# A change to a kernel

A Trainium2 kernel in raw Bass. Each change is traced through the code before it is run; then its result is given, and at the end why.

## The inputs

From the reference program:

~~~python
kernel_name = 'mk_adj_resnorm_d4_adj_r2_a13b54'
~~~

The reference program's inputs, by name, type and shape:

~~~text
x: float32 [4096, 128]
adj: float32 [4096, 4096]
L0_gnn_t: float32 [1]
L0_gnn_alpha: float32 [1]
L0_gnn_W: float32 [128, 128]
L0_gnn_b: float32 [128]
L1_gnn_W_msg: float32 [128, 128]
L1_gnn_b_msg: float32 [128]
L1_gnn_W_ih: float32 [384, 128]
L1_gnn_W_hh: float32 [384, 128]
L1_gnn_b_ih: float32 [384]
L1_gnn_b_hh: float32 [384]
L2_gnn_weight: float32 [128, 128]
L2_gnn_att_src: float32 [1, 4, 32]
L2_gnn_att_dst: float32 [1, 4, 32]
L2_gnn_bias: float32 [128]
L3_gnn_W: float32 [128, 128]
L3_gnn_B: float32 [128]
L3_gnn_mu: float32 [1]
L3_gnn_sigma: float32 [1]
~~~

## The kernel

This version passes the check below. Parts that the changes do not touch are left out, as marked.

~~~python
import concourse.bass as bass
from concourse import mybir
from contextlib import ExitStack
P = 128
N = 4096
F = 128
NT = N // P
CH = 512
NCH = N // CH
TPC = CH // P
TPB = 4
NBLK = NT // TPB
BW = TPB * CH
RING = 4
HEADS = 4
FO = F // HEADS
NTAU = 4
KEPT = NBLK // 2
EPS = 1e-5
CUTOFF = 0.5
TINY = 2.0 ** -60
W0T, WMT, WIT, WHT, W2T, W2N, W3N, WEND = 0, 128, 256, 640, 1024, 1152, 1280, 1408
C_BM, C_BI, C_BH, C_AD, C_AS, C_DG, CEND = 0, 1, 4, 7, 8, 9, 41
R_B0, R_B2, R_B3, R_AL, R_MU, R_SG, REND = 0, 128, 256, 384, 385, 386, 387
LN_EXP = "natural_log_exp_and_others"
HEAD_ORDER = (3, 2, 1, 0)
MASKED = 3
HALF = 2
ODD = NT // 2
FRESH = (0, 2, 4, 6)
STORED = (1, 3, 5, 7)
NF = len(FRESH)
NS = len(STORED)
NM = NCH * NF
PER_L0, PER_L1, PER_L2, PER_L3 = 23, 21, 15, 18
def half_masked(nt):
    return nt % 2 == 1
def block_order(c):
    return STORED[:3] + FRESH + STORED[3:] if c == 0 else tuple(range(NBLK))
def multiplied(c, b):
    return c * NBLK + block_order(c).index(b) + 1
def masked_squares(nt):
    return sum(1 + half_masked(i) for i in range(nt + 1))
def squares_before(nt):
    return masked_squares(nt - 1) if nt > 0 else -sum(1 + half_masked(i) for i in range(nt, 0))
class Order:
    def __init__(self, eng, sem):
        self.eng, self.sem, self.base, self.k = eng, sem, 0, 0
    def step(self, ins):
        ins.then_inc(self.sem, 1)
        self.k += 1
    def settle(self):
        self.eng.wait_ge(self.sem, self.base + self.k)
    def enter(self, c, first, per):
        self.start, self.per = self.base + self.k, per
        self.base, self.k = self.start + (c - first) * per, 0
    def leave(self, iterations):
        assert self.k == self.per, (self.k, self.per)
        self.base, self.k = self.start + iterations * self.per, 0
def gnn_layers_kernel(nc, adjT, adj, x_nat, x_T, wpack, cpack, rpack, out):
    fp32 = mybir.dt.float32
    ALU = mybir.AluOpType
    ACT = mybir.ActivationFunctionType
    ctx = ExitStack()
    with ctx:
        def sb(name, shape):
            return ctx.enter_context(nc.sbuf_tensor(name, shape, fp32))
        def sem(name):
            return ctx.enter_context(nc.semaphore(name))
        xa = sb("xa", [P, N])
        xb = sb("xb", [P, N])
        xt = sb("xt", [P, N])
        gat = sb("gat", [P, N])
        ring = sb("ring", [P, RING, TPB, CH])
        work = sb("work", [P, 2 * NTAU * HEADS * CH])
        tau = work[:, 0:NTAU * HEADS * CH].rearrange("p (b h q) -> p b h q", b=NTAU, h=HEADS)
        tau2 = work[:, NTAU * HEADS * CH:].rearrange("p (b h q) -> p b h q", b=NTAU, h=HEADS)
        rowacc = work[:, 0:BW]
        inv = work[:, :].rearrange("p (s w) -> p s w", s=NBLK)
        kr = work[:, 0:KEPT * BW].rearrange("p (s w) -> p s w", s=KEPT)
        ky = work[:, KEPT * BW:].rearrange("p (s w) -> p s w", s=KEPT)
        s_dram = nc.dram_tensor("s_kept", (NCH * NS, P, BW), fp32).ap()
# ... lines 83 to 86 left out
        bc = sb("bc", [P, REND])
# ... lines 88 to 95 left out
        oma, rmu, nk, br, bz, ksc, tinyc = (sc[:, i:i + 1] for i in range(7))
# ... lines 97 to 101 left out
        rows = sb("rows", [P, CH])
        agg = sb("agg", [P, CH])
        agg2 = sb("agg2", [P, CH])
        t0 = sb("t0", [P, CH])
# ... lines 106 to 108 left out
        pre = sb("pre", [P, CH])
        stage = sb("stage", [P, CH])
        stageT = sb("stageT", [P, CH])
        st = sb("st", [P, TPC, 6])
# ... lines 113 to 115 left out
        lg = sb("lg", [P, TPC])
        y0 = sb("y0", [P, TPC])
        n1 = sb("n1", [P, TPC])
        n2 = sb("n2", [P, TPC])
        rs = sb("rs", [P, TPC])
        nm = sb("nm", [P, TPC])
# ... lines 122 to 134 left out
        dv = pre[:, 0:TPC * 2 * FO].rearrange("p (t k) -> p t k", t=TPC)
        ps = ctx.enter_context(nc.psum_tensor("ps", [P, 8, CH], fp32))
        bank = [ps[:, i, :] for i in range(8)]
        l2_mv = bank[6][:, 0:2 * TPC].rearrange("p (t k) -> p t k", t=TPC)
        l2_ve, l2_n2 = (bank[6][:, 16 + i * TPC:16 + (i + 1) * TPC] for i in range(2))
        def tiles(ap):
            return ap.rearrange("p (t f) -> p t f", t=TPC)
        def by_head(ap):
            return ap.rearrange("p (a f) -> p a f", f=FO)
        def chunk(c):
            return bass.ds(c * CH, CH)
        def acc(c):
            return bank[0] if c % 2 else bank[7]
        def with_logits(t0, t1):
            return ps[:, 1:3, 0:2 * (F + 2 * HEADS)].rearrange("p b (t k) -> p b t k", t=2)[:, :, :, t0:t1]
        def sum_bank(c):
            return bank[4 + c % 2]
# ... lines 152 to 155 left out
        s_wp, s_cp, s_rp, s_xt, s_xt_rest = (sem("in_" + n) for n in ("weights", "columns", "rows", "xT", "xT_rest"))
        x_parts = (0, N // 8, N // 4, N // 2, N)
        s_xa = [sem(f"in_x_{i}") for i in range(RING)]
# ... lines 159 to 164 left out
            l0_xt_kept, l0_x_kept = (sem("l0_" + n) for n in (
                "block_multiplied", "block_summed", "rows_folded", "acc_taken", "mixed", "degree", "projected",
                "variance", "rstd_seed", "normed", "transposed", "xT_kept", "x_kept"))
        kp_cut, kp_seed, kp_inv, kp_s = (sem("kept_" + n) for n in ("cut", "seed", "inverse", "s"))
        kp_out = [sem(f"kept_stored_{j}") for j in range(KEPT)]
        kp_in = [sem(f"kept_loaded_{j}") for j in range(KEPT)]
        l1_mult, l1_acc_taken, l1_msg_ps, l1_msg, l1_rz, l1_n_ps, l1_gates, l1_npre, l1_n, l1_pre, l1_pre_tr, l1_var, \
            l1_seed, l1_norm, l1_tr, l1_xt, l1_xt_kept, l1_x_kept, l1_g_ps, l1_exps, l1_g = (
                sem("l1_" + n) for n in (
# ... lines 174 to 182 left out
            sem("l2_" + n) for n in ("denominators_read", "denominators_taken", "low_taken", "constants", "a_squared", "c_squared",
                                     "denominators_transposed", "denominators_inverted"))
        s_sel = sem("selections")
        l3_cut, l3_seed, l3_inv, l3_s, l3_mult, l3_acc_taken, l3_tr, l3_var, l3_rseed, l3_norm, l3_stored = (
            sem("l3_" + n) for n in ("cut", "seed", "inverse", "s", "block_multiplied", "acc_taken", "transposed",
                                     "variance", "rstd_seed", "normed", "stored"))
        def block_loaded(eng, layer, c, b):
            eng.wait_ge(blk_in[b % RING], 16 * (NBLK // RING * (layer * NCH + c) + b // RING + 1))
        block = ctx.enter_context(nc.Block())
        @block.sync
        def _(sp):
            def load(src, c, b):
                sp.dma_start(ring[:, b % RING, :, :].rearrange("p t q -> p (t q)"),
                             src[bass.ds(c * NBLK + b, 1)].rearrange("a p w -> (a p) w")).then_inc(blk_in[b % RING], 16)
            for b in range(RING):
                q = slice(x_parts[b], x_parts[b + 1])
                sp.dma_start(xa[:, q], x_nat[:, q]).then_inc(s_xa[b], 16)
                load(adjT, 0, b)
            sp.dma_start(rp[:, :], rpack).then_inc(s_rp, 16)
            sp.dma_start(cp[:, :], cpack).then_inc(s_cp, 16)
            sp.dma_start(wp[:, :], wpack).then_inc(s_wp, 16)
            def layer0(c, b):
                sp.wait_ge(l0_mult, c * NBLK + (b - RING + 1))
                sp.wait_ge(l0_sum, c * NBLK + (b - RING + 1))
                load(adjT, c, b)
            for b in range(RING, NBLK):
                layer0(0, b)
                if b == RING + 1:
                    sp.dma_start(xt[:, 0:2 * CH], x_T[:, 0:2 * CH]).then_inc(s_xt, 16)
            with sp.Fori(1, NCH) as c:
                for b in range(NBLK):
                    layer0(c, b)
            for b in range(RING):
                sp.wait_ge(l0_mult, NCH * NBLK - RING + b + 1)
                sp.wait_ge(l0_sum, NCH * NBLK - RING + b + 1)
                load(adjT, 0, b)
            def layer1(c, b):
                if b % 2:
                    sp.wait_ge(kp_cut, c * NBLK + (b - RING + 1))
                sp.wait_ge(l1_mult, c * NBLK + (b - RING + 1))
                load(adjT, c, b)
            for b in range(RING, NBLK):
# ... lines 225 to 241 left out
            def load_r(m):
                sp.dma_start(fresh(m), adjT[m // NF * NBLK + FRESH[m % NF]]).then_inc(blk_in[m % RING], 16)
            def load_s(c, b):
                sp.dma_start(inv[:, b, :], s_dram[c * NS + STORED.index(b)]).then_inc(kp_in[STORED.index(b)], 16)
            for m in range(RING - 1):
                sp.wait_ge(l2_mult, NCH * NT - (RING - 1 - m) * TPB)
                load_r(m)
            for j in range(KEPT):
                sp.wait_ge(kp_out[j], 16 * NCH)
            sp.wait_ge(l2_mult, NCH * NT - 2)
            load_s(0, 1)
            load_s(0, 5)
            sp.wait_ge(l2_mult, NCH * NT)
            for b in STORED:
                if b not in (1, 5):
                    load_s(0, b)
                if b == 3:
                    load_r(RING - 1)
            def store(c):
                sp.wait_ge(l3_norm, c + 1)
                sp.dma_start(out[:, c * CH:(c + 1) * CH], stage[:, :]).then_inc(l3_stored, 16)
            for c in range(NCH):
                for b in range(NBLK):
# ... lines 265 to 277 left out
        def _(pool):
            nc.gpsimd.memset(ones[:, :], 1.0).then_inc(s_ones, 1)
            nc.gpsimd.memset(ident[:, :], 0.0).then_inc(s_ident, 1)
            pool.wait_ge(s_ident, 1)
            nc.gpsimd.affine_select(out=ident[:, :], in_=ident[:, :], compare_op=ALU.not_equal, fill=1.0,
                                    base=0, pattern=[[-1, P]], channel_multiplier=1).then_inc(s_ident, 1)
            with pool.Fori(0, NCH) as c:
                pool.wait_ge(l1_norm, c + 1)
                nc.gpsimd.tensor_tensor(tiles(xa[:, chunk(c)]), tiles(stage[:, :]),
                                        bc[:, R_B2:R_B2 + F].unsqueeze(1).broadcast_to([P, TPC, F]), ALU.add)\
# ... lines 288 to 303 left out
        def _(pe):
            mm = nc.tensor.matmul
            def transpose(dst, src_, done):
                for t in range(TPC):
                    last = nc.tensor.transpose(dst[:, t * P:(t + 1) * P], src_[:, t * P:(t + 1) * P], ident[:, :])
                last.then_inc(done, 1)
            def setup():
                pe.wait_ge(s_rp, 16)
                pe.wait_ge(s_ones, 1)
                mm(bank[1][:, 0:REND], ones[0:1, :], rp[0:1, :], start=True, stop=True).then_inc(s_bc_ps, 1)
                pe.wait_ge(s_wp, 16)
                pe.wait_ge(s_att, 1)
                mm(bank[2], wp[:, W2N:W2N + F], attd[:, :, :].rearrange("p h m -> p (h m)"), start=True, stop=True)
                mm(bank[3][:, 0:2 * HEADS], wp[:, W2N:W2N + F], atts[:, :], start=True, stop=True).then_inc(s_wd_ps, 1)
                pe.wait_ge(s_ident, 2)
            def products(to, x, b, done):
                for t in range(TPB):
                    jt = b * TPB + t
                    last = mm(to, x[:, jt * P:(jt + 1) * P], ring[:, b % RING, t, :],
                              start=(jt == 0), stop=(jt == NT - 1))
                last.then_inc(done, 1)
            def l0_degree(c):
                pe.wait_ge(l0_fold, c + 1)
                for t in range(TPC):
                    last = mm(bank[2][:, t:t + 1], rows[:, t * P:(t + 1) * P], ones[:, 0:1], start=True, stop=True)
                last.then_inc(l0_deg, 1)
            def l0_project(c):
                pe.wait_ge(l0_mixed, c + 1)
                for t in range(TPC):
                    last = mm(bank[1][:, t * P:(t + 1) * P], agg2[:, t * P:(t + 1) * P], wp[:, W0T:W0T + F],
                              start=True, stop=True)
                last.then_inc(l0_proj, 1)
            def l0_transpose(c, first):
                if not first:
                    pe.wait_ge(l0_xt_kept, c)
                pe.wait_ge(l0_norm, c + 1)
                transpose(bank[3], xb[:, c * CH:(c + 1) * CH], l0_tr)
            def l0_chunk(c, tail, first_tail=False):
                for b in range(NBLK):
                    if tail and b == 0:
                        l0_degree(c - 1)
                    block_loaded(pe, 0, c, b)
                    if tail and b == 0:
                        pe.wait_ge(l0_acc_taken, c)
                    if not tail and b < RING:
                        pe.wait_ge(s_xa[b], 16)
                    products(bank[0], xa, b, l0_mult)
                    if not tail and b == RING + 1:
                        setup()
                    if tail and b == 0:
                        l0_project(c - 1)
                    if tail and b == 4:
                        l0_transpose(c - 1, first_tail)
            l0_chunk(0, tail=False)
            pe.wait_ge(s_bc, 1)
# ... lines 359 to 385 left out
            def l1_attend(c):
                pe.wait_ge(l1_xt, c + 1)
                wide = F + 2 * HEADS
                for t in range(TPC):
                    last = mm(bank[1 + t // 2][:, t % 2 * wide:(t % 2 + 1) * wide],
                              xt[:, c * CH + t * P:c * CH + (t + 1) * P], w2s, start=True, stop=True)
                last.then_inc(l1_g_ps, 1)
            def l1_chunk(c, tail, first=False, first_tail=False):
                for b in range(NBLK):
                    if first and b == 0:
                        l0_degree(NCH - 1)
                        pe.wait_ge(l0_norm, NCH - 1)
                    if first and b == NBLK - 1:
                        pe.wait_ge(l0_norm, NCH)
                    block_loaded(pe, 1, c, b)
                    products(acc(c), xb, b, l1_mult)
                    if first and b == 0:
                        l0_project(NCH - 1)
                    if first and b == 3:
                        l0_transpose(NCH - 1, False)
                    if tail and b == 0:
                        l1_message(c - 1, first_tail)
                    if tail and b == 1:
                        l1_products(c - 1)
                    if tail and b == 3:
                        l1_transpose_residual(c - 1)
                    if tail and b == 6:
                        l1_transpose(c - 1)
                if tail:
                    l1_attend(c - 1)
# ... lines 416 to 432 left out
            def l2_tail_low(c):
                pe.wait_ge(l2_acc_taken, c + 1)
                for t in range(TPC):
                    at, q = t * (2 * FO + 2 * HEADS), slice(t * P, (t + 1) * P)
                    mm(bank[6][:, at:at + 2 * FO], low[:, q], sel_n, start=True, stop=True)
                    last = mm(bank[6][:, at + 2 * FO:at + 2 * FO + 2 * HEADS], agg2[:, q], sel_d,
                              start=True, stop=True)
                last.then_inc(l2_den_tr, 1)
            def l2_tail_numerators(c):
                pe.wait_ge(l2_rden, 2 * c + 2)
                transpose(bank[6], agg, l2_tail_tr)
            def l2_transpose(c):
                pe.wait_ge(l2_norm, c + 1)
                transpose(bank[6], stage, l2_tr)
            def l2_project(c):
                pe.wait_ge(l2_xt, c + 1)
                for t in range(TPC):
                    last = mm(bank[6][:, t * P:(t + 1) * P], stageT[:, t * P:(t + 1) * P], wp[:, W3N:W3N + F],
                              start=True, stop=True)
                last.then_inc(l2_h_ps, 1)
# ... lines 453 to 534 left out
            def l3_block(c, b):
                order = block_order(c)
                if b in FRESH:
                    pe.wait_ge(l3_s, c * NF + FRESH.index(b) + 1)
                else:
                    pe.wait_ge(kp_in[STORED.index(b)], 16 * (c + 1))
                for t in range(TPB):
                    jt = b * TPB + t
                    last = mm(sum_bank(c), xt[:, jt * P:(jt + 1) * P], inv[:, b, t * CH:(t + 1) * CH],
                              start=(b == order[0] and t == 0), stop=(b == order[-1] and t == TPB - 1))
                last.then_inc(l3_mult, 1)
            l2_tail_low(NCH - 1)
            pe.wait_ge(l2_h, NCH - 1)
            l3_block(0, 1)
            l2_tail_numerators(NCH - 1)
            l3_block(0, 3)
            l3_block(0, 5)
            l3_block(0, 0)
            l2_transpose(NCH - 1)
            l3_block(0, 2)
            l2_project(NCH - 1)
            for b in block_order(0)[5:-1]:
                l3_block(0, b)
            pe.wait_ge(l2_h, NCH)
            l3_block(0, block_order(0)[-1])
            for c in range(1, NCH):
                for b in block_order(c):
                    l3_block(c, b)
# ... lines 563 to 566 left out
        def _(act):
            o = Order(act, act_order)
            fn = nc.scalar.activation
            act.preload_act_table_set(LN_EXP)
            act.wait_ge(s_bc_ps, 1)
            fn(bc[:, :], bank[1][:, 0:REND], ACT.Copy).then_inc(s_bc, 1)
            act.wait_ge(s_wd_ps, 1)
            fn(wd[:, :, :].rearrange("p h m -> p (h m)"), bank[2], ACT.Copy).then_inc(s_wd, 1)
            fn(ws, bank[3][:, 0:2 * HEADS], ACT.Copy).then_inc(s_wd, 1)
            act.dma_start(xt[:, 2 * CH:], x_T[:, 2 * CH:]).then_inc(s_xt_rest, 16)
            act.wait_ge(s_consts, 1)
            act.wait_ge(s_dt, 1)
# ... lines 579 to 585 left out
            def rstd_seed(c, var, seed):
                act.wait_ge(var, c + 1)
                o.step(fn(lg[:, :], ve[:, :], ACT.Ln))
                o.settle()
                fn(y0[:, :], lg[:, :], ACT.Exp, scale=-0.5).then_inc(seed, 1)
            def l0_take(c, first=False):
                act.wait_ge(l0_mult, (c + 1) * NBLK)
                if not first:
                    act.wait_ge(l0_mixed, c)
                fn(agg[:, :], bank[0], ACT.Copy, scale=bc[:, R_AL:R_AL + 1]).then_inc(l0_acc_taken, 1)
            def l0_keep_xt(c):
                act.wait_ge(l0_tr, c + 1)
                fn(xt[:, chunk(c)], bank[3], ACT.Copy).then_inc(l0_xt_kept, 1)
            l0_take(0, first=True)
            rstd_seed(0, l0_var, l0_seed)
            l0_keep_xt(0)
            with act.Fori(1, NCH - 1) as c:
                o.enter(c, 1, 1)
                l0_take(c)
                rstd_seed(c, l0_var, l0_seed)
                l0_keep_xt(c)
            o.leave(NCH - 2)
            def kept_seed(c, j, fresh=False):
                act.wait_ge(kp_cut, c * NBLK + 2 * (j + 1))
                if not fresh:
                    act.wait_ge(kp_out[j], c * 16)
                o.step(fn(ky[:, j, :], kr[:, j, :], ACT.Ln, bias=tinyc))
                o.settle()
                fn(ky[:, j, :], ky[:, j, :], ACT.Exp, scale=-1.0).then_inc(kp_seed, 1)
# ... lines 615 to 620 left out
            def kept_sense(c, j):
                kept_square(c, j)
                kept_exp(c, j)
            def kept_store(c, j):
                act.wait_ge(kp_s, c * KEPT + (j + 1))
                act.dma_start(s_dram[bass.ds(c * NS + j, 1)].rearrange("a p w -> (a p) w"), ky[:, j, :])\
                    .then_inc(kp_out[j], 16)
# ... lines 628 to 657 left out
            def l1_chunk(c, first_tail=False):
                l1_take(c - 1)
                if not first_tail:
                    l1_exp(c - 2)
                kept_sense(c - 1, 2)
                l1_relu(c - 1)
                kept_seed(c, 0)
                kept_store(c - 1, 2)
                kept_sense(c - 1, 3)
                l1_gate(c - 1)
                kept_square(c, 0)
                kept_store(c - 1, 3)
                l1_candidate(c - 1)
                kept_seed(c, 1)
                kept_exp(c, 0)
                rstd_seed(c - 1, l1_var, l1_seed)
                kept_seed(c, 2)
                kept_store(c, 0)
                kept_sense(c, 1)
                l1_keep_xt(c - 1)
                kept_seed(c, 3)
                kept_store(c, 1)
            l0_take(NCH - 1)
            kept_seed(0, 0, fresh=True)
            rstd_seed(NCH - 1, l0_var, l0_seed)
            kept_seed(0, 1, fresh=True)
            l0_keep_xt(NCH - 1)
            kept_sense(0, 0)
            kept_seed(0, 2, fresh=True)
            kept_store(0, 0)
            kept_sense(0, 1)
            kept_seed(0, 3, fresh=True)
            kept_store(0, 1)
            l1_chunk(1, first_tail=True)
            for c in range(2, NCH):
# ... lines 693 to 831 left out
        def _(dve):
            o = Order(dve, dve_order)
            v = nc.vector
            def step(ins):
                o.step(ins)
            def then(ins):
                o.step(ins)
                o.settle()
            def setup():
                then(v.memset(attd[:, :, :], 0.0))
                step(v.memset(atts[:, :], 0.0))
                then(v.memset(tinyc, TINY))
                dve.wait_ge(s_cp, 16)
                dve.wait_ge(s_ones, 1)
                for h in range(HEADS):
                    q = slice(h * FO, (h + 1) * FO)
                    step(v.tensor_scalar(attd[q, h, :], ones[q, :], cp[q, C_AD:C_AD + 1], None, ALU.mult))
                    step(v.tensor_copy(atts[q, h:h + 1], cp[q, C_AS:C_AS + 1]))
                    step(v.tensor_copy(atts[q, HEADS + h:HEADS + h + 1], cp[q, C_AD:C_AD + 1]))
                o.settle()
                step(v.tensor_tensor(br, cp[:, C_BI:C_BI + 1], cp[:, C_BH:C_BH + 1], ALU.add))
                v.tensor_tensor(bz, cp[:, C_BI + 1:C_BI + 2], cp[:, C_BH + 1:C_BH + 2], ALU.add).then_inc(s_att, 1)
                dve.wait_ge(s_bc, 1)
                step(v.tensor_scalar(oma, bc[:, R_AL:R_AL + 1], -1.0, 1.0, ALU.mult, ALU.add))
                step(v.reciprocal(rmu, bc[:, R_MU:R_MU + 1]))
                then(v.tensor_tensor(ksc, bc[:, R_SG:R_SG + 1], bc[:, R_SG:R_SG + 1], ALU.mult))
                then(v.tensor_scalar(ksc, ksc, -2.0, None, ALU.mult))
                v.reciprocal(nk, ksc).then_inc(s_consts, 1)
                dia = cp[:, C_DG:C_DG + NT]
                v.scalar_tensor_tensor(out=dtmp[:, 0, :], in0=dia, scalar=CUTOFF, in1=dia, op0=ALU.is_lt,
                                       op1=ALU.mult).then_inc(s_dt, 1)
                dve.wait_ge(s_dt, 1)
                dve.wait_ge(s_dy0, 1)
                then(v.tensor_tensor(dtmp[:, 2, :], dtmp[:, 0, :], dtmp[:, 1, :], ALU.mult))
                v.scalar_tensor_tensor(out=dtmp[:, 1, :], in0=dtmp[:, 2, :], scalar=2.0, in1=dtmp[:, 1, :],
                                       op0=ALU.subtract, op1=ALU.mult).then_inc(s_dy1, 1)
                dve.wait_ge(s_dsig, 1)
                v.tensor_scalar(sdg[:, :], dtmp[:, 1, :], -1.0, None, ALU.mult).then_inc(s_sdg, 1)
            def variance(src, done):
                for t in range(TPC):
                    step(v.bn_stats(st[:, t, :], src[:, t * P:(t + 1) * P]))
                o.settle()
                me, qe, mo, qo = (st[:, :, i] for i in (1, 2, 4, 5))
                dif, dif2, q = (mv[:, i, :] for i in (1, 2, 3))
                step(v.tensor_tensor(msum, me, mo, ALU.add))
                step(v.tensor_tensor(q, qe, qo, ALU.add))
                then(v.tensor_tensor(dif, me, mo, ALU.subtract))
                step(v.tensor_scalar(q, q, 1.0 / F, EPS, ALU.mult, ALU.add))
                then(v.scalar_tensor_tensor(out=dif2, in0=dif, scalar=0.25, in1=dif, op0=ALU.mult, op1=ALU.mult))
                v.tensor_tensor(ve[:, :], q, dif2, ALU.add).then_inc(done, 1)
# ... lines 882 to 894 left out
            def normalise(src, done, to=stage):
                for t in range(TPC):
                    last = v.tensor_scalar(to[:, t * P:(t + 1) * P], src[:, t * P:(t + 1) * P],
                                           rs[:, t:t + 1], nm[:, t:t + 1], ALU.mult, ALU.add)
                last.then_inc(done, 1)
            def l0_mix(c):
                dve.wait_ge(l0_acc_taken, c + 1)
                v.scalar_tensor_tensor(out=agg2[:, :], in0=xt[:, chunk(c)], scalar=oma, in1=agg[:, :],
                                       op0=ALU.mult, op1=ALU.add).then_inc(l0_mixed, 1)
            def l0_residual(c):
                d0, d1, d2, d3 = (dg[:, i, :] for i in range(4))
                dve.wait_ge(l0_deg, c + 1)
                then(v.tensor_scalar(d0, bank[2][:, 0:TPC], bc[:, R_AL:R_AL + 1], oma, ALU.mult, ALU.add))
                then(v.scalar_tensor_tensor(out=d1, in0=d0, scalar=0.0, in1=d0, op0=ALU.is_equal, op1=ALU.add))
                then(v.reciprocal(d2, d1))
                then(v.scalar_tensor_tensor(out=d3, in0=d0, scalar=0.0, in1=d2, op0=ALU.not_equal, op1=ALU.mult))
                dve.wait_ge(l0_proj, c + 1)
                for t in range(TPC):
                    step(v.scalar_tensor_tensor(out=t0[:, t * P:(t + 1) * P], in0=bank[1][:, t * P:(t + 1) * P],
                                                scalar=d3[:, t:t + 1], in1=bc[:, R_B0:R_B0 + F],
                                                op0=ALU.mult, op1=ALU.add))
                o.settle()
                then(v.scalar_tensor_tensor(out=pre[:, :], in0=t0[:, :], scalar=0.0, in1=xa[:, chunk(c)],
                                            op0=ALU.max, op1=ALU.add))
                variance(pre, l0_var)
            def l0_finish(c, first=False):
                rstd(l0_seed, c)
                normalise(pre, l0_norm, xb[:, chunk(c)])
            def l0_chunk(c, tail, first_tail=False):
                for b in range(NBLK):
                    block_loaded(dve, 0, c, b)
                    src = ring[:, b % RING, :, :].rearrange("p t q -> p (t q)")
                    if b == 0:
                        if tail:
                            dve.wait_ge(l0_fold, c)
                        v.tensor_copy(rowacc, src).then_inc(l0_sum, 1)
                    else:
                        dve.wait_ge(l0_sum, c * NBLK + b)
                        v.tensor_tensor(rowacc, rowacc, src, ALU.add).then_inc(l0_sum, 1)
                    if not tail and b == RING + 1:
                        setup()
                    if tail and b == 0:
                        l0_mix(c - 1)
                    if tail and b == 1:
                        l0_residual(c - 1)
                    if tail and b == 3:
                        l0_finish(c - 1, first_tail)
                dve.wait_ge(l0_sum, (c + 1) * NBLK)
                then(v.tensor_tensor(rowacc[:, 0:2 * CH], rowacc[:, 0:2 * CH], rowacc[:, 2 * CH:4 * CH], ALU.add))
                v.tensor_tensor(rows[:, :], rowacc[:, 0:CH], rowacc[:, CH:2 * CH], ALU.add).then_inc(l0_fold, 1)
            l0_chunk(0, tail=False)
            dve.wait_ge(s_xt, 16)
            for i in range(RING):
                dve.wait_ge(s_xa[i], 16)
            l0_chunk(1, tail=True, first_tail=True)
            dve.wait_ge(s_xt_rest, 16)
            with dve.Fori(2, NCH) as c:
                o.enter(c, 2, PER_L0)
                l0_chunk(c, tail=True)
            o.leave(NCH - 2)
            def l1_argument(c):
                dve.wait_ge(l1_gates, 2 * c + 1)
                dve.wait_ge(l1_n_ps, c + 1)
                then(v.scalar_tensor_tensor(out=pre[:, :], in0=bank[5], scalar=cp[:, C_BH + 2:C_BH + 3], in1=t1[:, :],
                                            op0=ALU.add, op1=ALU.mult))
                v.tensor_tensor(agg2[:, :], pre[:, :], bank[4], ALU.add).then_inc(l1_npre, 1)
# ... lines 961 to 985 left out
            def kept_cut(c, j, fresh=False):
                block_loaded(dve, 1, c, 2 * j + 1)
                if not fresh:
                    dve.wait_ge(kp_inv, c * KEPT + (j - KEPT + 1))
                a = ring[:, (2 * j + 1) % RING, :, :].rearrange("p t q -> p (t q)")
                v.scalar_tensor_tensor(out=kr[:, j, :], in0=a, scalar=CUTOFF, in1=a, op0=ALU.is_lt,
                                       op1=ALU.mult).then_inc(kp_cut, NBLK // KEPT)
            def kept_refine(c, j):
                dve.wait_ge(kp_seed, c * KEPT + (j + 1))
                then(v.tensor_tensor(kr[:, j, :], kr[:, j, :], ky[:, j, :], ALU.mult))
                v.scalar_tensor_tensor(out=ky[:, j, :], in0=kr[:, j, :], scalar=2.0, in1=ky[:, j, :],
                                       op0=ALU.subtract, op1=ALU.mult).then_inc(kp_inv, 1)
            def l1_chunk(c, kept=True, first_tail=False):
                if kept:
                    kept_cut(c, 0)
                if not first_tail:
                    l1_attend(c - 2)
                kept_refine(c - 1, 3)
                if kept:
                    kept_refine(c, 0)
                    kept_cut(c, 1)
                l1_argument(c - 1)
                l1_residual(c - 1)
                if kept:
                    kept_cut(c, 2)
                l1_variance(c - 1)
                if kept:
                    kept_refine(c, 1)
                l1_finish(c - 1, first_tail)
                if kept:
                    kept_cut(c, 3)
                    kept_refine(c, 2)
# ... lines 1018 to 1024 left out
                                 ident[:, MASKED * FO + 2:MASKED * FO + 3], ALU.add))
            v.tensor_copy(sel_d[:, HEADS + MASKED:HEADS + MASKED + 1],
                          ident[:, MASKED * FO + 1:MASKED * FO + 2]).then_inc(s_sel, 1)
            dve.wait_ge(l0_fold, NCH)
            kept_cut(0, 0, fresh=True)
            l0_mix(NCH - 1)
            l0_residual(NCH - 1)
            l0_finish(NCH - 1)
            kept_cut(0, 1, fresh=True)
            kept_refine(0, 0)
            kept_cut(0, 2, fresh=True)
# ... lines 1036 to 1207 left out
_INS = ['adjT', 'adj', 'x_nat', 'x_T', 'wpack', 'cpack', 'rpack']
def kernel(**inputs):
# ... lines 1210 to 1232 left out
    for name in _INS:
        v = _np.ascontiguousarray(arrays[name])
        dram[f"in_{name}_dram"] = v
        args.append(nc.dram_tensor(f"in_{name}_dram", v.shape, _mybir.dt.from_np(v.dtype), kind="ExternalInput").ap())
    args.append(nc.dram_tensor("out_0_dram", (P, N), _mybir.dt.from_np(_np.dtype('float32')), kind="ExternalOutput").ap())
# ... lines 1238 to 1241 left out
~~~

## The check

Each version is built for the chip and then run in the instruction-level simulator with its race detector on. The run must end, and the outputs must be finite and agree with the reference within bounds. A version can fail by a data race, a semaphore race, a deadlock, NaN or inf, wrong values, a read of memory that it has not written, or a refusal by the build. The simulator fills memory that was never written with NaN and refuses most reads of bytes that still belong to an earlier tile.

## Change 1, to the kernel above

~~~diff
--- before.py
+++ after.py
@@ -27,8 +27,9 @@
 MASKED = 3
 HALF = 2
 ODD = NT // 2
-FRESH = (0, 2, 4, 6)
-STORED = (1, 3, 5, 7)
+FRESH = (0, 2, 6)
+STORED = (1, 3, 5, 7, 4)
+EARLY = 4
 NF = len(FRESH)
 NS = len(STORED)
 NM = NCH * NF
@@ -36,7 +37,7 @@
 def half_masked(nt):
     return nt % 2 == 1
 def block_order(c):
-    return STORED[:3] + FRESH + STORED[3:] if c == 0 else tuple(range(NBLK))
+    return (1, 3, 5, 4, 0, 2, 6, 7) if c == 0 else tuple(range(NBLK))
 def multiplied(c, b):
     return c * NBLK + block_order(c).index(b) + 1
 def masked_squares(nt):
@@ -75,7 +76,7 @@
         work = sb("work", [P, 2 * NTAU * HEADS * CH])
         tau = work[:, 0:NTAU * HEADS * CH].rearrange("p (b h q) -> p b h q", b=NTAU, h=HEADS)
         tau2 = work[:, NTAU * HEADS * CH:].rearrange("p (b h q) -> p b h q", b=NTAU, h=HEADS)
-        rowacc = work[:, 0:BW]
+        total = work[:, BW:2 * BW]
         inv = work[:, :].rearrange("p (s w) -> p s w", s=NBLK)
         kr = work[:, 0:KEPT * BW].rearrange("p (s w) -> p s w", s=KEPT)
         ky = work[:, KEPT * BW:].rearrange("p (s w) -> p s w", s=KEPT)
@@ -135,6 +136,10 @@
         dv = pre[:, 0:TPC * 2 * FO].rearrange("p (t k) -> p t k", t=TPC)
         ps = ctx.enter_context(nc.psum_tensor("ps", [P, 8, CH], fp32))
         bank = [ps[:, i, :] for i in range(8)]
+        rowacc = ps[:, 4:8, :].rearrange("p a q -> p (a q)")
+        kr_e, ky_e = kr[:, KEPT - 1, :], ky[:, KEPT - 1, :]
+        l0_mv = bank[2][:, 64:64 + 2 * TPC].rearrange("p (t k) -> p t k", t=TPC)
+        l0_ve, l0_n2, l0_d = (bank[2][:, 80 + i * TPC:80 + (i + 1) * TPC] for i in range(3))
         l2_mv = bank[6][:, 0:2 * TPC].rearrange("p (t k) -> p t k", t=TPC)
         l2_ve, l2_n2 = (bank[6][:, 16 + i * TPC:16 + (i + 1) * TPC] for i in range(2))
         def tiles(ap):
@@ -144,7 +149,7 @@
         def chunk(c):
             return bass.ds(c * CH, CH)
         def acc(c):
-            return bank[0] if c % 2 else bank[7]
+            return bank[7] if c % 2 else bank[0]
         def with_logits(t0, t1):
             return ps[:, 1:3, 0:2 * (F + 2 * HEADS)].rearrange("p b (t k) -> p b t k", t=2)[:, :, :, t0:t1]
         def sum_bank(c):
@@ -167,7 +172,7 @@
                 "variance", "rstd_seed", "normed", "transposed", "xT_kept", "x_kept"))
         kp_cut, kp_seed, kp_inv, kp_s = (sem("kept_" + n) for n in ("cut", "seed", "inverse", "s"))
         kp_out = [sem(f"kept_stored_{j}") for j in range(KEPT)]
-        kp_in = [sem(f"kept_loaded_{j}") for j in range(KEPT)]
+        kp_in = [sem(f"kept_loaded_{j}") for j in range(NS)]
         l1_mult, l1_acc_taken, l1_msg_ps, l1_msg, l1_rz, l1_n_ps, l1_gates, l1_npre, l1_n, l1_pre, l1_pre_tr, l1_var, \
             l1_seed, l1_norm, l1_tr, l1_xt, l1_xt_kept, l1_x_kept, l1_g_ps, l1_exps, l1_g = (
                 sem("l1_" + n) for n in (
@@ -183,6 +188,9 @@
             sem("l2_" + n) for n in ("denominators_read", "denominators_taken", "low_taken", "constants", "a_squared", "c_squared",
                                      "denominators_transposed", "denominators_inverted"))
         s_sel = sem("selections")
+        l0_copied, l0_sum_g, l0_added, l0_half, l0_rstd = (
+            sem("l0_" + n) for n in ("block_copied", "blocks_summed_pool", "pool_sum_added", "rows_half", "rstd"))
+        e_cut, e_seed, e_inv, e_s, e_out = (sem("early_" + n) for n in ("cut", "seed", "inverse", "s", "stored"))
         l3_cut, l3_seed, l3_inv, l3_s, l3_mult, l3_acc_taken, l3_tr, l3_var, l3_rseed, l3_norm, l3_stored = (
             sem("l3_" + n) for n in ("cut", "seed", "inverse", "s", "block_multiplied", "acc_taken", "transposed",
                                      "variance", "rstd_seed", "normed", "stored"))
@@ -201,21 +209,21 @@
             sp.dma_start(rp[:, :], rpack).then_inc(s_rp, 16)
             sp.dma_start(cp[:, :], cpack).then_inc(s_cp, 16)
             sp.dma_start(wp[:, :], wpack).then_inc(s_wp, 16)
-            def layer0(c, b):
-                sp.wait_ge(l0_mult, c * NBLK + (b - RING + 1))
-                sp.wait_ge(l0_sum, c * NBLK + (b - RING + 1))
-                load(adjT, c, b)
-            for b in range(RING, NBLK):
-                layer0(0, b)
-                if b == RING + 1:
+            def summed(c, b):
+                if b in (2, 3, 5):
+                    sp.wait_ge(l0_sum_g, 2 * c + (2 if b == 5 else 1))
+                elif b == 0:
+                    sp.wait_ge(l0_copied, c + 1)
+                else:
+                    sp.wait_ge(l0_sum, 4 * c + {1: 1, 4: 2, 6: 3, 7: 4}[b])
+                if b == EARLY:
+                    sp.wait_ge(e_cut, c + 1)
+            for k in range(RING, NCH * NBLK + RING):
+                sp.wait_ge(l0_mult, k - RING + 1)
+                summed((k - RING) // NBLK, (k - RING) % NBLK)
+                load(adjT, k // NBLK % NCH, k % NBLK)
+                if k == RING + 1:
                     sp.dma_start(xt[:, 0:2 * CH], x_T[:, 0:2 * CH]).then_inc(s_xt, 16)
-            with sp.Fori(1, NCH) as c:
-                for b in range(NBLK):
-                    layer0(c, b)
-            for b in range(RING):
-                sp.wait_ge(l0_mult, NCH * NBLK - RING + b + 1)
-                sp.wait_ge(l0_sum, NCH * NBLK - RING + b + 1)
-                load(adjT, 0, b)
             def layer1(c, b):
                 if b % 2:
                     sp.wait_ge(kp_cut, c * NBLK + (b - RING + 1))
@@ -248,15 +256,15 @@
                 load_r(m)
             for j in range(KEPT):
                 sp.wait_ge(kp_out[j], 16 * NCH)
+            sp.wait_ge(e_out, 16 * NCH)
             sp.wait_ge(l2_mult, NCH * NT - 2)
             load_s(0, 1)
             load_s(0, 5)
+            load_s(0, 4)
             sp.wait_ge(l2_mult, NCH * NT)
-            for b in STORED:
-                if b not in (1, 5):
-                    load_s(0, b)
-                if b == 3:
-                    load_r(RING - 1)
+            load_s(0, 3)
+            load_r(RING - 1)
+            load_s(0, 7)
             def store(c):
                 sp.wait_ge(l3_norm, c + 1)
                 sp.dma_start(out[:, c * CH:(c + 1) * CH], stage[:, :]).then_inc(l3_stored, 16)
@@ -281,6 +289,24 @@
             pool.wait_ge(s_ident, 1)
             nc.gpsimd.affine_select(out=ident[:, :], in_=ident[:, :], compare_op=ALU.not_equal, fill=1.0,
                                     base=0, pattern=[[-1, P]], channel_multiplier=1).then_inc(s_ident, 1)
+            add = nc.gpsimd.tensor_tensor
+            def flat(slot):
+                return ring[:, slot, :, :].rearrange("p t q -> p (t q)")
+            for c in range(NCH):
+                block_loaded(pool, 0, c, 2)
+                block_loaded(pool, 0, c, 3)
+                if c > 0:
+                    pool.wait_ge(l0_fold, c)
+                add(total, flat(2), flat(3), ALU.add).then_inc(l0_sum_g, 1)
+                block_loaded(pool, 0, c, 5)
+                pool.wait_ge(l0_sum_g, 2 * c + 1)
+                add(total, total, flat(1), ALU.add).then_inc(l0_sum_g, 1)
+                pool.wait_ge(l0_sum, 4 * (c + 1))
+                add(total[:, 0:2 * CH], total[:, 0:2 * CH], total[:, 2 * CH:4 * CH], ALU.add).then_inc(l0_half, 1)
+                pool.wait_ge(l0_half, c + 1)
+                if c > 0:
+                    pool.wait_ge(l0_deg, c)
+                add(rows[:, :], total[:, 0:CH], total[:, CH:2 * CH], ALU.add).then_inc(l0_fold, 1)
             with pool.Fori(0, NCH) as c:
                 pool.wait_ge(l1_norm, c + 1)
                 nc.gpsimd.tensor_tensor(tiles(xa[:, chunk(c)]), tiles(stage[:, :]),
@@ -340,8 +366,6 @@
                 transpose(bank[3], xb[:, c * CH:(c + 1) * CH], l0_tr)
             def l0_chunk(c, tail, first_tail=False):
                 for b in range(NBLK):
-                    if tail and b == 0:
-                        l0_degree(c - 1)
                     block_loaded(pe, 0, c, b)
                     if tail and b == 0:
                         pe.wait_ge(l0_acc_taken, c)
@@ -352,6 +376,8 @@
                         setup()
                     if tail and b == 0:
                         l0_project(c - 1)
+                    if tail and b == 1:
+                        l0_degree(c - 1)
                     if tail and b == 4:
                         l0_transpose(c - 1, first_tail)
             l0_chunk(0, tail=False)
@@ -393,14 +419,16 @@
             def l1_chunk(c, tail, first=False, first_tail=False):
                 for b in range(NBLK):
                     if first and b == 0:
-                        l0_degree(NCH - 1)
                         pe.wait_ge(l0_norm, NCH - 1)
+                        pe.wait_ge(l0_acc_taken, NCH)
                     if first and b == NBLK - 1:
                         pe.wait_ge(l0_norm, NCH)
                     block_loaded(pe, 1, c, b)
                     products(acc(c), xb, b, l1_mult)
                     if first and b == 0:
                         l0_project(NCH - 1)
+                    if first and b == 1:
+                        l0_degree(NCH - 1)
                     if first and b == 3:
                         l0_transpose(NCH - 1, False)
                     if tail and b == 0:
@@ -545,18 +573,16 @@
                 last.then_inc(l3_mult, 1)
             l2_tail_low(NCH - 1)
             pe.wait_ge(l2_h, NCH - 1)
-            l3_block(0, 1)
-            l2_tail_numerators(NCH - 1)
-            l3_block(0, 3)
-            l3_block(0, 5)
-            l3_block(0, 0)
-            l2_transpose(NCH - 1)
-            l3_block(0, 2)
-            l2_project(NCH - 1)
-            for b in block_order(0)[5:-1]:
+            for i, b in enumerate(block_order(0)):
+                if i == NBLK - 1:
+                    pe.wait_ge(l2_h, NCH)
                 l3_block(0, b)
-            pe.wait_ge(l2_h, NCH)
-            l3_block(0, block_order(0)[-1])
+                if i == 0:
+                    l2_tail_numerators(NCH - 1)
+                if i == 3:
+                    l2_transpose(NCH - 1)
+                if i == 4:
+                    l2_project(NCH - 1)
             for c in range(1, NCH):
                 for b in block_order(c):
                     l3_block(c, b)
@@ -568,6 +594,12 @@
             o = Order(act, act_order)
             fn = nc.scalar.activation
             act.preload_act_table_set(LN_EXP)
+            def l0_copy(c):
+                block_loaded(act, 0, c, 0)
+                if c > 0:
+                    act.wait_ge(l0_sum, 4 * c)
+                fn(rowacc, ring[:, 0, :, :].rearrange("p t q -> p (t q)"), ACT.Copy).then_inc(l0_copied, 1)
+            l0_copy(0)
             act.wait_ge(s_bc_ps, 1)
             fn(bc[:, :], bank[1][:, 0:REND], ACT.Copy).then_inc(s_bc, 1)
             act.wait_ge(s_wd_ps, 1)
@@ -592,19 +624,48 @@
                 act.wait_ge(l0_mult, (c + 1) * NBLK)
                 if not first:
                     act.wait_ge(l0_mixed, c)
-                fn(agg[:, :], bank[0], ACT.Copy, scale=bc[:, R_AL:R_AL + 1]).then_inc(l0_acc_taken, 1)
+                fn(bank[3], bank[0], ACT.Copy, scale=bc[:, R_AL:R_AL + 1]).then_inc(l0_acc_taken, 1)
+            def l0_rstd_seed(c):
+                act.wait_ge(l0_var, c + 1)
+                o.step(fn(lg[:, :], l0_ve, ACT.Ln))
+                o.settle()
+                o.step(fn(y0[:, :], lg[:, :], ACT.Exp, scale=-0.5))
+                o.settle()
+                fn(n1[:, :], y0[:, :], ACT.Square).then_inc(l0_seed, 1)
+            def l0_normalise(c):
+                act.wait_ge(l0_rstd, c + 1)
+                for t in range(TPC):
+                    last = fn(xb[:, c * CH + t * P:c * CH + (t + 1) * P], pre[:, t * P:(t + 1) * P], ACT.Identity,
+                              scale=rs[:, t:t + 1], bias=nm[:, t:t + 1])
+                last.then_inc(l0_norm, 1)
+            def early_seed(c):
+                act.wait_ge(e_cut, c + 1)
+                if c > 0:
+                    act.wait_ge(e_out, 16 * c)
+                o.step(fn(ky_e, kr_e, ACT.Ln, bias=tinyc))
+                o.settle()
+                fn(ky_e, ky_e, ACT.Exp, scale=-1.0).then_inc(e_seed, 1)
+            def early_sense(c):
+                act.wait_ge(e_inv, c + 1)
+                o.step(fn(ky_e, ky_e, ACT.Square, bias=rmu))
+                o.settle()
+                fn(ky_e, ky_e, ACT.Exp, scale=nk).then_inc(e_s, 1)
+            def early_store(c):
+                act.wait_ge(e_s, c + 1)
+                act.dma_start(s_dram[c * NS + STORED.index(EARLY)], ky_e).then_inc(e_out, 16)
             def l0_keep_xt(c):
                 act.wait_ge(l0_tr, c + 1)
                 fn(xt[:, chunk(c)], bank[3], ACT.Copy).then_inc(l0_xt_kept, 1)
-            l0_take(0, first=True)
-            rstd_seed(0, l0_var, l0_seed)
-            l0_keep_xt(0)
-            with act.Fori(1, NCH - 1) as c:
-                o.enter(c, 1, 1)
-                l0_take(c)
-                rstd_seed(c, l0_var, l0_seed)
-                l0_keep_xt(c)
-            o.leave(NCH - 2)
+            early_seed(0)
+            for c in range(1, NCH):
+                l0_take(c - 1, first=c == 1)
+                l0_copy(c)
+                early_sense(c - 1)
+                l0_rstd_seed(c - 1)
+                early_store(c - 1)
+                l0_normalise(c - 1)
+                l0_keep_xt(c - 1)
+                early_seed(c)
             def kept_seed(c, j, fresh=False):
                 act.wait_ge(kp_cut, c * NBLK + 2 * (j + 1))
                 if not fresh:
@@ -679,13 +740,17 @@
                 kept_store(c, 1)
             l0_take(NCH - 1)
             kept_seed(0, 0, fresh=True)
-            rstd_seed(NCH - 1, l0_var, l0_seed)
+            early_sense(NCH - 1)
+            early_store(NCH - 1)
+            l0_rstd_seed(NCH - 1)
+            l0_normalise(NCH - 1)
             kept_seed(0, 1, fresh=True)
             l0_keep_xt(NCH - 1)
             kept_sense(0, 0)
             kept_seed(0, 2, fresh=True)
             kept_store(0, 0)
             kept_sense(0, 1)
+            act.wait_ge(e_out, 16 * NCH)
             kept_seed(0, 3, fresh=True)
             kept_store(0, 1)
             l1_chunk(1, first_tail=True)
@@ -899,59 +964,84 @@
                 last.then_inc(done, 1)
             def l0_mix(c):
                 dve.wait_ge(l0_acc_taken, c + 1)
-                v.scalar_tensor_tensor(out=agg2[:, :], in0=xt[:, chunk(c)], scalar=oma, in1=agg[:, :],
+                v.scalar_tensor_tensor(out=agg2[:, :], in0=xt[:, c * CH:(c + 1) * CH], scalar=oma, in1=bank[3],
                                        op0=ALU.mult, op1=ALU.add).then_inc(l0_mixed, 1)
             def l0_residual(c):
                 d0, d1, d2, d3 = (dg[:, i, :] for i in range(4))
                 dve.wait_ge(l0_deg, c + 1)
-                then(v.tensor_scalar(d0, bank[2][:, 0:TPC], bc[:, R_AL:R_AL + 1], oma, ALU.mult, ALU.add))
-                then(v.scalar_tensor_tensor(out=d1, in0=d0, scalar=0.0, in1=d0, op0=ALU.is_equal, op1=ALU.add))
+                step(v.tensor_scalar(d0, bank[2][:, 0:TPC], bc[:, R_AL:R_AL + 1], oma, ALU.mult, ALU.add))
+                then(v.tensor_scalar(l0_d, bank[2][:, 0:TPC], bc[:, R_AL:R_AL + 1], oma, ALU.mult, ALU.add))
+                then(v.scalar_tensor_tensor(out=d1, in0=l0_d, scalar=0.0, in1=d0, op0=ALU.is_equal, op1=ALU.add))
                 then(v.reciprocal(d2, d1))
-                then(v.scalar_tensor_tensor(out=d3, in0=d0, scalar=0.0, in1=d2, op0=ALU.not_equal, op1=ALU.mult))
+                then(v.scalar_tensor_tensor(out=d3, in0=l0_d, scalar=0.0, in1=d2, op0=ALU.not_equal, op1=ALU.mult))
                 dve.wait_ge(l0_proj, c + 1)
                 for t in range(TPC):
-                    step(v.scalar_tensor_tensor(out=t0[:, t * P:(t + 1) * P], in0=bank[1][:, t * P:(t + 1) * P],
+                    step(v.scalar_tensor_tensor(out=bank[1][:, t * P:(t + 1) * P], in0=bank[1][:, t * P:(t + 1) * P],
                                                 scalar=d3[:, t:t + 1], in1=bc[:, R_B0:R_B0 + F],
                                                 op0=ALU.mult, op1=ALU.add))
                 o.settle()
-                then(v.scalar_tensor_tensor(out=pre[:, :], in0=t0[:, :], scalar=0.0, in1=xa[:, chunk(c)],
+                then(v.scalar_tensor_tensor(out=pre[:, :], in0=bank[1], scalar=0.0, in1=xa[:, c * CH:(c + 1) * CH],
                                             op0=ALU.max, op1=ALU.add))
-                variance(pre, l0_var)
-            def l0_finish(c, first=False):
-                rstd(l0_seed, c)
-                normalise(pre, l0_norm, xb[:, chunk(c)])
-            def l0_chunk(c, tail, first_tail=False):
-                for b in range(NBLK):
-                    block_loaded(dve, 0, c, b)
-                    src = ring[:, b % RING, :, :].rearrange("p t q -> p (t q)")
-                    if b == 0:
-                        if tail:
-                            dve.wait_ge(l0_fold, c)
-                        v.tensor_copy(rowacc, src).then_inc(l0_sum, 1)
-                    else:
-                        dve.wait_ge(l0_sum, c * NBLK + b)
-                        v.tensor_tensor(rowacc, rowacc, src, ALU.add).then_inc(l0_sum, 1)
-                    if not tail and b == RING + 1:
-                        setup()
-                    if tail and b == 0:
-                        l0_mix(c - 1)
-                    if tail and b == 1:
-                        l0_residual(c - 1)
-                    if tail and b == 3:
-                        l0_finish(c - 1, first_tail)
-                dve.wait_ge(l0_sum, (c + 1) * NBLK)
-                then(v.tensor_tensor(rowacc[:, 0:2 * CH], rowacc[:, 0:2 * CH], rowacc[:, 2 * CH:4 * CH], ALU.add))
-                v.tensor_tensor(rows[:, :], rowacc[:, 0:CH], rowacc[:, CH:2 * CH], ALU.add).then_inc(l0_fold, 1)
-            l0_chunk(0, tail=False)
-            dve.wait_ge(s_xt, 16)
-            for i in range(RING):
-                dve.wait_ge(s_xa[i], 16)
-            l0_chunk(1, tail=True, first_tail=True)
-            dve.wait_ge(s_xt_rest, 16)
-            with dve.Fori(2, NCH) as c:
-                o.enter(c, 2, PER_L0)
-                l0_chunk(c, tail=True)
-            o.leave(NCH - 2)
+                for t in range(TPC):
+                    step(v.bn_stats(st[:, t, :], pre[:, t * P:(t + 1) * P]))
+                o.settle()
+                for t in range(TPC):
+                    step(v.bn_aggr(l0_mv[:, t, :], st[:, t, :]))
+                o.settle()
+                v.tensor_scalar(l0_ve, l0_mv[:, :, 1], EPS, None, ALU.add).then_inc(l0_var, 1)
+            def l0_scale(c):
+                dve.wait_ge(l0_seed, c + 1)
+                then(v.scalar_tensor_tensor(out=l0_n2, in0=n1[:, :], scalar=-0.5, in1=l0_ve,
+                                            op0=ALU.mult, op1=ALU.mult))
+                then(v.scalar_tensor_tensor(out=rs[:, :], in0=l0_n2, scalar=1.5, in1=y0[:, :],
+                                            op0=ALU.add, op1=ALU.mult))
+                v.scalar_tensor_tensor(out=nm[:, :], in0=l0_mv[:, :, 0], scalar=-1.0, in1=rs[:, :],
+                                       op0=ALU.mult, op1=ALU.mult).then_inc(l0_rstd, 1)
+            def l0_add(c, b, k):
+                block_loaded(dve, 0, c, b)
+                if k == 1:
+                    dve.wait_ge(l0_copied, c + 1)
+                else:
+                    dve.wait_ge(l0_sum, 4 * c + k - 1)
+                to = total if b == NBLK - 1 else rowacc
+                v.tensor_tensor(to, rowacc, ring[:, b % RING, :, :].rearrange("p t q -> p (t q)"), ALU.add)\
+                    .then_inc(l0_sum, 1)
+            def l0_add_pool(c):
+                dve.wait_ge(l0_sum_g, 2 * (c + 1))
+                dve.wait_ge(l0_sum, 4 * c + 3)
+                v.tensor_tensor(rowacc, rowacc, total, ALU.add).then_inc(l0_added, 1)
+                dve.wait_ge(l0_added, c + 1)
+            def early_cut(c):
+                a = ring[:, EARLY % RING, :, :].rearrange("p t q -> p (t q)")
+                v.scalar_tensor_tensor(out=kr_e, in0=a, scalar=CUTOFF, in1=a, op0=ALU.is_lt, op1=ALU.mult)\
+                    .then_inc(e_cut, 1)
+            def early_refine(c):
+                dve.wait_ge(e_seed, c + 1)
+                then(v.tensor_tensor(kr_e, kr_e, ky_e, ALU.mult))
+                v.scalar_tensor_tensor(out=ky_e, in0=kr_e, scalar=2.0, in1=ky_e, op0=ALU.subtract, op1=ALU.mult)\
+                    .then_inc(e_inv, 1)
+            for c in range(NCH):
+                if c > 0:
+                    l0_mix(c - 1)
+                l0_add(c, 1, 1)
+                if c == 1:
+                    for i in range(RING):
+                        dve.wait_ge(s_xa[i], 16)
+                if c > 0:
+                    early_refine(c - 1)
+                    l0_residual(c - 1)
+                l0_add(c, 4, 2)
+                if c == 0:
+                    setup()
+                    dve.wait_ge(s_xt, 16)
+                if c == 1:
+                    dve.wait_ge(s_xt_rest, 16)
+                early_cut(c)
+                if c > 0:
+                    l0_scale(c - 1)
+                l0_add(c, 6, 3)
+                l0_add_pool(c)
+                l0_add(c, 7, 4)
             def l1_argument(c):
                 dve.wait_ge(l1_gates, 2 * c + 1)
                 dve.wait_ge(l1_n_ps, c + 1)
@@ -1025,11 +1115,11 @@
                                  ident[:, MASKED * FO + 2:MASKED * FO + 3], ALU.add))
             v.tensor_copy(sel_d[:, HEADS + MASKED:HEADS + MASKED + 1],
                           ident[:, MASKED * FO + 1:MASKED * FO + 2]).then_inc(s_sel, 1)
-            dve.wait_ge(l0_fold, NCH)
+            l0_mix(NCH - 1)
             kept_cut(0, 0, fresh=True)
-            l0_mix(NCH - 1)
+            early_refine(NCH - 1)
             l0_residual(NCH - 1)
-            l0_finish(NCH - 1)
+            l0_scale(NCH - 1)
             kept_cut(0, 1, fresh=True)
             kept_refine(0, 0)
             kept_cut(0, 2, fresh=True)
~~~

### Trace

1. The diff, in order.
- FRESH becomes (0,2,6) and STORED (1,3,5,7,4). NF=3, NS=5, NM=24, and block_order(0)=(1,3,5,4,0,2,6,7).
- `rowacc` moves from work slot 0 to PSUM banks 4-7. `total` is work[BW:2BW]. New views are `kr_e`, `ky_e` and the bank 2 columns `l0_mv`, `l0_ve`, `l0_n2`, `l0_d`.
- `acc` swaps banks 0 and 7. kp_in gains a fifth entry, and ten semaphores are new.
- SP: one unrolled layer 0 load loop with `summed`; an added e_out wait; load_s(0,4) early.
- Pool: sums blocks 2, 3, 5 and folds.
- PE: l0_degree moves to b==1, layer 1 waits for l0_acc_taken, and the layer 3 chunk 0 order is looped.
- ACT: copies block 0, normalises layer 0, and runs the early block's chain.
- DVE: the layer 0 body is rewritten and the l0_fold wait before kept_cut(0,0) is removed.

2. Is the row sum complete? ACT copies block 0. DVE adds 1, 4, 6, 7 as k=1..4. Pool adds 2+3, then slot 1 after `block_loaded(pool, 0, c, 5)`, which is block 5. All eight are counted once. The last DVE add writes `total`, and Pool halves and folds it.

3. Can a ring slot be overwritten early? At k=4, SP waits l0_mult 1 and l0_copied 1 (block 0). k=5: l0_sum 1. k=6 and 7: l0_sum_g 1. k=8: l0_sum 2 and e_cut 1 (block 4). k=9: l0_sum_g 2. k=10 and 11: l0_sum 3 and 4. Middle trip, k=40: summed(4,4), l0_sum 18, e_cut 5. Last, k=67: summed(7,7), l0_sum 32, loading layer 1's block 3. Each block has PE plus its other readers covered.

4. Is `rowacc` ordered? ACT's l0_copy(c) waits l0_sum 4c, so it follows the last read of chunk c-1. DVE k=1 waits l0_copied c+1, and later adds wait the previous count. l0_add_pool waits l0_sum 4c+3 and l0_sum_g 2c+2, then DVE waits l0_added before k=4 reads. PE writes only banks 0-3 in layer 0, so no collision arises in 4-7.

5. Is `total` ordered? Pool's first add waits l0_fold c, and its second waits l0_sum_g 2c+1. DVE overwrites `total` after l0_added. Pool's half waits l0_sum 4(c+1), and the fold waits l0_half. `rows` is rewritten only after l0_deg c. Pool's own dependencies all carry semaphores, which the Trainium skill's GPSIMD Engine Reference demands where cores cross partitions.

6. Operand legality. The PSUM page allows a VectorE instruction one tensor input from PSUM. l0_add takes rowacc with ring, l0_add_pool rowacc with `total`, and l0_mix xt with bank 3. d1 takes l0_d with d0, which is why d0 is kept in SBUF as well. d3 takes l0_d with d2, the bank 1 update takes bc, and l0_scale pairs PSUM with n1, y0, rs. One PSUM input each, all fp32. Pool touches only SBUF.

7. Bank 2. PE's l0_degree(c-1) writes columns 0-3 of it with start=True. Could ACT or DVE still be reading l0_ve or l0_mv of c-2? In chunk c-1 at b==4 PE waited l0_norm for c-2, which follows l0_rstd, hence both reads. For c=1, ACT's wd copy from bank 2 precedes l0_take(0), whose l0_acc_taken PE awaited. Between l0_var and l0_seed ACT reads bank 2, while DVE does l0_add(c,4) on banks 4-7 and early_cut in SBUF. No overlap.

8. Banks 1 and 3. l0_project(c-1) follows that same l0_norm wait for c-2, so the in-place bank 1 values are read out. In layer 1, `pe.wait_ge(l0_norm, NCH - 1)` stands before it. Bank 3: ACT's take writes, DVE's mix reads, and transpose waits l0_norm of the same chunk, which lies behind the mix. ACT's next take follows its own keep_xt, with early_seed's settle between.

9. SBUF reuse. `pre` of chunk c is written after l0_deg c+1, behind PE's l0_norm c wait, so ACT's normalise of c-1 is finished. agg2 is rewritten after DVE waited l0_proj. y0 and n1 are rewritten after ACT waited l0_rstd. xb is read by PE only after l0_norm. DVE's early_cut(c) rewrites kr_e after early_refine(c-1), with l0_residual's settles between.

10. What did the removed l0_fold wait protect? kept_cut(0,0) writes kr[0], the old rowacc, now unused. kept_cut(0,1) writes kr[1], which is `total`; l0_residual(7) before it waited l0_deg 8, itself behind l0_fold 8. ky[3] equals ky_e: kept_seed(0,3) follows `act.wait_ge(e_out, 16 * NCH)`. kr[3] is last read by early_refine(7).

11. Deadlock at startup? ACT copies block 0, then waits s_bc_ps. PE reaches setup after block 5, whose load needs only l0_sum 1. DVE's setup gives s_att before waiting s_bc. s_xt is issued at k=5. The circle does not close.

12. Deadlock on trip c? ACT take(c-1) needs PE's chunk c-1, then copy(c) frees SP's block 4. DVE add 1, early_refine (e_seed from the previous trip) and residual (PE b==0 and b==1) follow; add 4 and cut give e_cut; scale needs ACT's seed; normalise frees PE's b==4 transpose; keep_xt and early_seed follow. At the end, DVE's mix(7), kept_cut(0,0), early_refine(7), residual, scale match ACT's take, kept_seed, sense, seed, normalise. No cycle.

13. `acc` swap: layer 1 chunk 0 goes into bank 0 after l0_acc_taken 8. Chunk 1 uses bank 7 after PE waited l0_fold 8 in l0_degree(7). Layer 2's use of banks 0 and 7 is left out.

14. DRAM: kept_store writes c*5+j, j=0..3, early_store c*5+4, in a tensor of 40 rows. SP waits all kp_out and e_out. One e_out store is in flight at a time, since early_seed waits 16*c.

15. load_s(0,4) at l2_mult 254 writes inv[4], which is tau2[0]. Slots 1 and 5 are tau[1] and tau2[1], already free there; with two tiles outstanding that fits indices 2 and 3 being live. The tile-to-index lines are left out, and no printed line contradicts it.

16. Layer 3 order: block 7 stays last, behind l2_h NCH. The transpose now precedes the l3_s 1 wait, and the projection follows only l3_s 1, so PE waits for less than before. load_r(3) is now chunk 1's block 0, a prefetch into ring slot 3 after l2_mult 256. Whether the left-out l3 schedule on ACT and DVE assumes four fresh blocks cannot be seen.

17. Weighing: no printed line gives a fault. The riskiest new access is PSUM rowacc shared by ACT and DVE, closed by `act.wait_ge(l0_sum, 4 * c)` and the l0_copied wait. The remaining risk lies in left-out layer 2 and 3 lines meeting NF=3 and the early slot 4 load. The forecast is that the version passes.

Verdict before the run: it passes the check (chance of passing: 77 in 100).

### Result

The version passed the check. It also gave the right result on a Trainium2 chip.

## Why change 1 passed

A near version failed with a data race:

~~~text
PsumBankConflict: PSUM bank conflict (core 0): PE WRITE(ps) and the earlier DVE READ(ps) both use PSUM bank 7, partitions 0-31, and nothing orders them: the earlier instruction is DVE instruction #249 and engine PE is only synchronized with DVE instructions through #246.
Prior Instruction I-9219 : DVE TensorTensor wait:S[l0_block_summed]>=31 out=[dt.float32@work_set+2048:[[16384, 128], [1, 2048]]] in=[dt.float32@ps_set+2048:[[4096, 128], [1, 2048]], dt.float32@ring_set+6144:[[8192, 128], [1, 2048]]] op=AluOpType.add  update:S[l0_block_summed]++1
[cut]
~~~

From that version to this one:

~~~diff
--- before.py
+++ after.py
@@ -150,5 +150,5 @@
             return bass.ds(c * CH, CH)
         def acc(c):
-            return bank[0] if c % 2 else bank[7]
+            return bank[7] if c % 2 else bank[0]
         def with_logits(t0, t1):
             return ps[:, 1:3, 0:2 * (F + 2 * HEADS)].rearrange("p b (t k) -> p b t k", t=2)[:, :, :, t0:t1]
@@ -421,4 +421,5 @@
                     if first and b == 0:
                         pe.wait_ge(l0_norm, NCH - 1)
+                        pe.wait_ge(l0_acc_taken, NCH)
                     if first and b == NBLK - 1:
                         pe.wait_ge(l0_norm, NCH)
~~~

The easiest break is the handoff of PSUM banks 4-7. `rowacc` now spans them, and DVE's last layer 0 add still reads all four, bank 7 included, while PE moves on to layer 1.

The near version kept `return bank[0] if c % 2 else bank[7]`, so layer 1 chunk 0 wrote bank 7. Its message names I-9219: a DVE add waiting `l0_block_summed` >= 31, which is 4*7+3, so `l0_add(7, 7, 4)`. PE was synchronized only through DVE #246, and this add is #249.

Here `return bank[7] if c % 2 else bank[0]` gives chunk 0 bank 0. That bank is still read by ACT's `l0_take(NCH - 1)`, and `pe.wait_ge(l0_acc_taken, NCH)` orders this. Bank 7 is first written in chunk 1. By then PE has run `l0_degree(NCH - 1)`, which waits `l0_fold` 8. Pool signals that only after `pool.wait_ge(l0_sum, 4 * (c + 1))`, here 32, the add's own increment.

The deciding rule, that two engines' accesses to one PSUM bank and quadrant need an order, comes from the message. The Trainium skill's PSUM page states it too, and says the hardware does not arbitrate such a collision. In the old kernel `rowacc` lay in SBUF, so bank 7 had no such reader.

The trace in hindsight. The forecast was right. Step 13 decided it: bank 0 behind `l0_acc_taken` 8, bank 7 behind `l0_fold` 8. Step 17 ranked the ACT and DVE sharing of `rowacc` first; the near run points to PE against DVE instead.

Step 11 is false: "block 5, whose load needs only l0_sum 1". At k=5 SP also waits `l0_mult` 2, queued behind k=4's `l0_copied` 1; still no cycle.

Step 16 is false: "PE waits for less than before". `l3_block(0, 4)` adds a wait for `kp_in[4]` 16 before the transpose.

Steps 13 (layer 2 banks), 15 (live tile indices) and 16 (layer 3 schedule) rested on left-out lines. The pass, on simulator and chip, shows no failure from them in these runs.

To carry over. When an SBUF accumulator moves into PSUM banks that a later phase reuses, trace PE's first write to each bank back through semaphores to the accumulator's last reader, and recheck any bank swapped in for the bank it replaced.
